# A change to a kernel

A Trainium2 kernel in raw Bass. Each change is traced through the code before it is run; then its result is given, and at the end why.

## The inputs

From the reference program:

~~~python
kernel_name = 'mk_gnn_resnorm_d1_gnn_r64_a62aba'
_drawn_inputs = setup_inputs
def setup_inputs(seed: int=0):
    np.random.seed(seed)
    _w = jnp.asarray
    def _rec_inputs():
        import jax
        import jax.numpy as jnp
        _gk = jax.random.key(seed)
        x = -0.0003713 + 1 * jax.random.normal(jax.random.fold_in(_gk, 1), (100000, 128), jnp.float32)
        src = jax.random.randint(jax.random.fold_in(_gk, 2), (50000,), 0, 100000, jnp.int32)
        dst = jnp.minimum((100000 * jax.random.uniform(jax.random.fold_in(_gk, 3), (50000,)) ** 2.0).astype(jnp.int32), 99999)
        _o = jnp.argsort(dst, stable=True)
        src = src[_o]
        dst = dst[_o]
        edge_attr_64 = 0.000155561 + 1.00019 * jax.random.normal(jax.random.fold_in(_gk, 11), (50000, 64), jnp.float32)
        return (x, src, dst, edge_attr_64)
    x, src, dst, edge_attr_64 = _rec_inputs()
    def _L0_gnn_setup():
        import jax, jax.numpy as jnp
        import numpy as np
        N, E, D, ED = (100000, 9375, 128, 64)
        RMS_EPS = 1.1920929e-07
        DEG_POWER = 0.5
        key = jax.random.key(seed)
        ks = jax.random.split(key, 12)
        s = 0.05
        return {'x': jax.random.normal(ks[0], (N, D), jnp.float32), 'edge_index': jax.random.randint(ks[1], (2, E), 0, N, jnp.int32), 'edge_attr': jax.random.normal(ks[2], (E, ED), jnp.float32), 'W1n': jax.random.normal(ks[3], (D, D), jnp.float32) * s, 'b1n': jnp.zeros((D,), jnp.float32), 'W2n': jax.random.normal(ks[4], (D, D), jnp.float32) * s, 'b2n': jnp.zeros((D,), jnp.float32), 'W1e': jax.random.normal(ks[5], (ED, D), jnp.float32) * s, 'b1e': jnp.zeros((D,), jnp.float32), 'W2e': jax.random.normal(ks[6], (D, D), jnp.float32) * s, 'b2e': jnp.zeros((D,), jnp.float32), 'gin_eps': jnp.float32(0.0), 'rms_w': jnp.ones((D,), jnp.float32)}
    _L0_gnn_all = _L0_gnn_setup()
    _L0_gnn_in = {k: v for k, v in _L0_gnn_all.items() if k in ('W1n', 'b1n', 'W2n', 'b2n', 'W1e', 'b1e', 'W2e', 'b2e', 'gin_eps', 'rms_w')}
    del _L0_gnn_all
    return {'x': x, 'src': src, 'dst': dst, 'edge_attr_64': edge_attr_64, 'L0_gnn_W1n': _L0_gnn_in['W1n'], 'L0_gnn_b1n': _L0_gnn_in['b1n'], 'L0_gnn_W2n': _L0_gnn_in['W2n'], 'L0_gnn_b2n': _L0_gnn_in['b2n'], 'L0_gnn_W1e': _L0_gnn_in['W1e'], 'L0_gnn_b1e': _L0_gnn_in['b1e'], 'L0_gnn_W2e': _L0_gnn_in['W2e'], 'L0_gnn_b2e': _L0_gnn_in['b2e'], 'L0_gnn_gin_eps': _L0_gnn_in['gin_eps'], 'L0_gnn_rms_w': _L0_gnn_in['rms_w']}
def setup_inputs(seed=0):
    import zlib
    import numpy as np
    out = dict(_drawn_inputs(seed))
    spreads = {'L0_gnn_b1n': (0.0, 0.413),
     'L0_gnn_b2n': (0.0, 0.1),
     'L0_gnn_b1e': (0.0, 2.0),
     'L0_gnn_b2e': (0.0, 2.0),
     'L0_gnn_rms_w': (1.0, 0.2)}
    factors = {'edge_attr_64': 6.833, 'L0_gnn_W1e': 6.826, 'L0_gnn_W2e': 5.415}
    for name, (base, spread) in spreads.items():
        noise = np.random.default_rng([zlib.crc32(name.encode()), seed]).standard_normal(out[name].shape)
        drawn = base * np.exp(spread * noise) if base else spread * noise
        out[name] = jnp.asarray(drawn.astype(out[name].dtype))
    for name, factor in factors.items():
        out[name] = (out[name] * factor).astype(out[name].dtype)
    return out
~~~

## The kernel

This version passes the check below. Parts that the changes do not touch are left out, as marked.

~~~python
import concourse.bass as bass
from concourse import mybir
from contextlib import ExitStack
class Count:
    def __init__(self, i, per, base, first=1, last=2):
        self.i, self.per, self.base, self.first, self.last = i, per, base, first, last
    def __add__(self, k):
        return Count(self.i, self.per, self.base + k, self.first, self.last)
    def __sub__(self, k):
        return Count(self.i, self.per, self.base - k, self.first, self.last)
    def __mul__(self, k):
        return Count(self.i, self.per * k, self.base * k, self.first, self.last)
    def __floordiv__(self, k):
        assert self.per % k == 0
        return Count(self.i, self.per // k, self.base // k, self.first, self.last)
    def below(self, limit):
        lo, hi = self.per * self.first + self.base, self.per * (self.last - 1) + self.base
        assert hi < limit or lo >= limit
        return hi < limit
    def value(self):
        return self.i * self.per + self.base if self.base >= 0 else self.i * self.per - -self.base
def build(nc, x, src, dst, edge_attr, W1n, b1n, W2n, b2n, W1e, b1e, W2e, b2e, gin_eps, rms_w, out):
    f32 = mybir.dt.float32
    bf16 = mybir.dt.bfloat16
    f16 = mybir.dt.float16
    i32 = mybir.dt.int32
    ALU = mybir.AluOpType
    ACT = mybir.ActivationFunctionType
    P = 128
    N, D = x.shape
    E, ED = edge_attr.shape
    RMS_EPS = 1.1920929e-07
    EPS_FLOOR = 1e-12
    LN_EPS = 1e-05
    TB = 4
    W = TB * P
    G = 7
    T = -(-E // (P * G * 2 * TB)) * G * 2 * TB
    TG = T // G
    SEG = P * TG
    BATCHES = T // TB
    GB = TG // TB
    PAIRS = BATCHES // 2
    REST = E - (G - 1) * SEG
    FULL_P, LAST_T = REST // TG, REST % TG
    assert 0 < FULL_P < P and 0 < LAST_T and TG % TB == 0 and BATCHES % 2 == 0
    NO_NODE = 2 * N
    XS = 34
    ER = 4
    SUMP = 4
    SPILL_LAG = 7
    CHUNK = 14
    STAGES = 3
    CHUNKS = T // CHUNK
    assert TG % CHUNK == 0 and T % CHUNK == 0
    DR = 4
    JOIN_STEP = 5
    JOIN_AT = 8
    ROWS = FULL_P // 32 * 32
    SKIP = 1000000.0
    BIG = 65536.0
    LOW = 2 * P
    HIGH = -(-N // LOW)
    HIGH += HIGH % 2
    CS = 4
    LISTS_AT, TURN_AT, JOINS_AT, OPS = 3, 36, 42, 2
    CHUNK_BITS = 2
    KCH = 1 << CHUNK_BITS
    KEYS = KCH * P
    HIGHS = -(-N // KEYS)
    DIGIT = 2048
    CANDS = -(-E // DIGIT)
    COLS = HIGHS + CANDS
    assert COLS <= W // 2 and 2 * HIGH <= HIGHS * KCH and HIGH <= W and DIGIT * CANDS < 65504
    assert E < 65504 and (N + P) * 2 < 2 ** 24
    NPP = N // P
    NREM = N - NPP * P
    BN = 16
    SPB = BN // TB
    BROWS = BN * P
    BLOCKS = -(-N // BROWS)
    LASTC = (N - (BLOCKS - 1) * BROWS) // P
    assert 0 < LASTC < BN and NREM
    STEPS = SPB * BLOCKS
    XR, AR = 4, 4
    RR, ZR = 4, 16
    OUT_LAG = 6
    OR = 4
    SPLIT = BLOCKS - 4
    ALONE = 128
    assert ALONE % (SPB * XR) == 0 and ALONE <= SPLIT * SPB
    agg_d = nc.dram_tensor("agg_scratch", (N + P, D), f32)
    agg_rows = agg_d[:, :]
    key_d = nc.dram_tensor("src_key_scratch", (T * P,), f16)
    spill_d = nc.dram_tensor("sums_scratch", (P, T, D), f32)
    with ExitStack() as ctx:
        def sb(name, shape, dt=f32):
            return ctx.enter_context(nc.sbuf_tensor(name, shape, dt))
        def sem(name):
            return ctx.enter_context(nc.semaphore(name))
        def sems(name, n):
            return [sem(f"{name}{i}") for i in range(n)]
        ident = sb("ident", [P, P])
        iota_i = sb("iota_i", [P, HIGH], i32)
        iota_h = sb("iota_h", [P, HIGH], f16)
        key_i = sb("key_i", [P, KCH], i32)
        key_no = sb("key_no", [P, KCH])
        iota_x = sb("iota_x", [P, COLS], f16)
        ones_b = sb("ones_b", [P, P], bf16)
        w1e = sb("w1e", [ED, D])
        w2e = sb("w2e", [D, D])
        w1n = sb("w1n", [D, D])
        w2n = sb("w2n", [D, D])
        b1e_c = sb("b1e_c", [D, 1])
        b1n_c = sb("b1n_c", [D, 1])
        rms_b = sb("rms_b", [P, D])
        eps1 = sb("eps1", [P, 1])
        eps_abs = sb("eps_abs", [P, 1])
        eps_sign = sb("eps_sign", [P, 1])
        eps_inv = sb("eps_inv", [P, 1])
        rms_eps = sb("rms_eps", [P, 1])
        ln_eps = sb("ln_eps", [P, 1])
        bias_r = sb("bias_r", [3, 2, D])
        bias_p = sb("bias_p", [3, 3, 2, D], bf16)
        bias = sb("bias", [P, 2, TB, D], bf16)
# ... lines 126 to 131 left out
        def sb(name, shape, dt=f32):
            return counting.enter_context(nc.sbuf_tensor(name, shape, dt))
# ... lines 134 to 139 left out
        def sb(name, shape, dt=f32):
            return listing.enter_context(nc.sbuf_tensor(name, shape, dt))
# ... lines 142 to 144 left out
        def sb(name, shape, dt=f32):
            return ctx.enter_context(nc.sbuf_tensor(name, shape, dt))
        staged = sb("staged", [P, STAGES, CHUNK, D])
        persistent, early = ctx, ctx.enter_context(ExitStack())
        def sb(name, shape, dt=f32):
            return early.enter_context(nc.sbuf_tensor(name, shape, dt))
# ... lines 151 to 171 left out
        tops_f = sb("tops_f", [1, G - 1])
        src_x = sb("src_x", [P, T], i32)
        src_top = sb("src_top", [P, T])
        cont = sb("cont", [P, T])
        length = sb("length", [P, T])
        deg = sb("deg", [P, DR, TB])
        root = sb("root", [P, 2, TB])
        ds = sb("ds", [P, 2, TB])
        digits = sb("digits", [P, KCH, COLS], f16)
        ea = sb("ea", [P, ER, 2 * TB, ED])
        highq = sb("highq", [P, ER, 2 * W], f16)
        stepping = early.enter_context(ExitStack())
        def sb(name, shape, dt=f32):
            return stepping.enter_context(nc.sbuf_tensor(name, shape, dt))
        steps = sb("steps", [P, CS, TB, LOW], f16)
        stepping.close()
        def sb(name, shape, dt=f32):
            return early.enter_context(nc.sbuf_tensor(name, shape, dt))
        picks = sb("picks", [P, 2, KCH, W], f16)
        summing = early.enter_context(ExitStack())
        def sb(name, shape, dt=f32):
            return summing.enter_context(nc.sbuf_tensor(name, shape, dt))
# ... lines 194 to 208 left out
        cand_len_i = sb("cand_len_i", [P, CANDS], i32)
        cand_low_i = sb("cand_low_i", [P, CANDS], i32)
        summing.close()
        def sb(name, shape, dt=f32):
            return early.enter_context(nc.sbuf_tensor(name, shape, dt))
        sums = sb("sums", [P, SUMP, 2 * TB, D])
        picked = sb("picked", [P, TB, COLS], f16)
        weights = sb("weights", [P, 2, TB, D])
        eaT = sb("eaT", [ED, 2, W])
        he = sb("he", [P, 2, W])
        msg = sb("msg", [P, 2, TB, D])
        early.close()
        def sb(name, shape, dt=f32):
            return persistent.enter_context(nc.sbuf_tensor(name, shape, dt))
        xn = sb("xn", [P, XR, BN, D])
# ... lines 224 to 244 left out
        ps = [ctx.enter_context(nc.psum_tensor(f"bank{i}", [P, 512], f32)) for i in range(8)]
# ... lines 246 to 288 left out
        first_picked = sem("first_picked")
        deg_picked = sem("deg_picked")
        deg_floored = sem("deg_floored")
        deg_ready = sem("deg_ready")
        root_ready = sem("root_ready")
        ds_ready = sem("ds_ready")
        eaT_done = sem("eaT_done")
        eaT_ready = sem("eaT_ready")
        h_done = sem("h_done")
        h_ready = sem("h_ready")
        m_done = sem("m_done")
        msg_ready = sem("msg_ready")
        weighed = sem("weighed")
# ... lines 302 to 340 left out
        def at(n):
            return n.value() if isinstance(n, Count) else n
        def need(eng, s, value):
            if isinstance(value, Count):
                assert value.per * value.first + value.base > 0
            if not (isinstance(value, int) and value <= 0):
                eng.wait_ge(s, at(value))
        def apart(eng, passed):
            eng.sem_inc(passed, 1)
        def run(eng, total, unroll, step, tail=0, peel=0):
            rounds = total // unroll - peel
            for n in range(unroll):
                step(n, n % unroll)
            with eng.Fori(1, rounds) as i:
                for u in range(unroll):
                    step(Count(i, unroll, u, 1, rounds), u)
            for n in range(rounds * unroll, total + tail):
                step(n, n % unroll)
# ... lines 359 to 361 left out
            def written(lo, hi):
                for n in range(lo, hi):
                    step(n, n % unroll)
            def looped(lo, hi):
                with eng.Fori(lo, hi) as i:
                    for u in range(unroll):
                        step(Count(i, unroll, u, lo, hi), u)
# ... lines 369 to 376 left out
        def solo(m):
            return m < ALONE if isinstance(m, int) else m.below(ALONE)
        def live(n, total):
            return not isinstance(n, int) or 0 <= n < total
        def late(B):
            return isinstance(B, int) and B >= BLOCKS - 2
        def scaled_steps(n, u, lag, near):
            if not isinstance(n, int) or n < STEPS + 4:
                return [(n - lag, u - lag)] if live(n - lag, STEPS) else []
            def reached(i):
                return min(STEPS + 4 - lag + 2 * (i - STEPS - 4), i - near)
            return [(m, m) for m in range(reached(n), min(reached(n + 1), STEPS))]
        def block_loads(B, ring):
            return (B // ring + 1 + (isinstance(B, int) and B == BLOCKS - 1)) * 16
        def ag_landed(B, slot):
            return block_loads(B, AR) - 16 * (slot == 0)
        def place(n, u):
            return n // SPB, (u // SPB) % XR, (u // SPB) % AR, (u % SPB) * TB
        ZERO_FIRST, ZERO_THEN = 8, 20
        ZERO_AHEAD = len(agg_zeroed)
        ZERO_TILES = -(-NPP // BN)
        ZERO_DMAS = ZERO_TILES + 2
        WEIGHTS = 8
        COUNTS = ((0, 1), (6, 7))
        def count_bank(b, j):
            return ps[COUNTS[b % 2][j // 2]][:, j % 2 * (W // 2):j % 2 * (W // 2) + COLS]
        DST_DMAS = G + 2
        ROW_BANKS = ((2, 3), (4, 5), (6, 7))
        def pair_rows(q):
            return max(0, min(2 * TB, LAST_T - q * 2 * TB)) if q * 2 < GB else 0
        def ea_dmas(q):
            return 1 if q * 2 >= GB else 3 if pair_rows(q) else 2
        def ea_loaded(b):
            q = b // 2
            return 16 * sum(ea_dmas(k) for k in range(q % ER, q + 1, ER))
        ag_zero = agg_d[0:NPP * P, :].rearrange("(p i) d -> p i d", p=P)
        def block_rows(t, B):
            lo, w = (N - BROWS * (B + 1), BN) if B < BLOCKS - 1 else (NREM, LASTC)
            return t[lo:lo + w * P, :].rearrange("(p i) d -> p i d", p=P)
        def store_step(eng, B, o, k):
            c, w = k * TB, min(TB, LASTC - k * TB)
            eng.wait_ge(fin_dve, SPB + k + 1)
            eng.wait_ge(fin_last, B * SPB + min(k + 1, SPB - 1))
            eng.dma_start(block_rows(out, B)[:, c:c + w, :], on[:, o, c:c + w, :]).then_inc(out_sent[o], 16)
        @block.sync
        def _(sp):
            def src_rows(lo, hi, s, n, landed):
                sp.dma_start(src_x[lo:hi, s * TG:s * TG + n],
                             bass.AP(src.tensor, (G - 1 - s) * SEG + lo * TG, [[TG, hi - lo], [1, n]])).then_inc(landed, 16)
# ... lines 426 to 432 left out
            def zero(first, last):
                for k in range(first, min(last, ZERO_TILES)):
                    c, w = k * BN, min(BN, NPP - k * BN)
                    need(sp, agg_zeroed[k % ZERO_AHEAD], 16 * (k // ZERO_AHEAD))
                    sp.dma_start(ag_zero[:, c:c + w, :], zeros[:, 0:w, :]).then_inc(agg_zeroed[k % ZERO_AHEAD], 16)
            zero(0, 2)
            for o, i in ((w1e[:, :], W1e), (w2e[:, :], W2e), (w1n[:, :], W1n), (w2n[:, :], W2n),
                         (b1e_c[:, :], b1e.rearrange("(p o) -> p o", o=1)),
                         (b1n_c[:, :], b1n.rearrange("(p o) -> p o", o=1)),
                         (rms_b[:, :], rms_w.rearrange("(o d) -> o d", o=1).partition_broadcast(P)),
                         (eps1[:, :], gin_eps.rearrange("(o d) -> o d", o=1).partition_broadcast(P))):
                sp.dma_start(o, i).then_inc(wts_in, 16)
            sp.dma_start(tops_i[:, :], bass.AP(dst.tensor, SEG - 1, [[SEG, 1], [SEG, G - 1]]),
                         allow_slow_non_contiguous=True).then_inc(tops_in, 16)
            sp.dma_start(cand_i[:, :], bass.AP(dst.tensor, 0, [[0, P], [DIGIT, CANDS]]),
                         allow_slow_non_contiguous=True).then_inc(cand_in, 16)
            for k, b2 in ((0, b2e), (1, b2n)):
                sp.dma_start(bias_r[:, k, :], b2.rearrange("(o d) -> o d", o=1).partition_broadcast(3)).then_inc(bias_in, 16)
# ... lines 451 to 454 left out
            def row_loads(q):
                need(sp, picks_ready, (q - ER + 1) * 2)
                sp.dma_start(highq[:, q % ER, :],
                             key_d[q * 2 * W:(q + 1) * 2 * W].rearrange("(o c) -> o c", o=1).partition_broadcast(P)
                             ).then_inc(highq_in[q % ER], 16)
            def edge_loads(q):
                s, first, v = q * 2 // GB, q * 2 * TB % TG, pair_rows(q)
                def rows(lo, hi, n):
                    sp.dma_start(ea[lo:hi, q % ER, 0:n, :].rearrange("p t d -> p (t d)"),
                                 bass.AP(edge_attr.tensor, ((G - 1 - s) * SEG + lo * TG + first) * ED,
                                         [[TG * ED, hi - lo], [1, n * ED]])).then_inc(ea_in[q % ER], 16)
                need(sp, eaT_done, (q - ER + 1) * 2)
                if s > 0:
# ... lines 468 to 473 left out
            def spill(q):
                sp.wait_ge(summed, (q + 1) * 2 * TB)
                need(sp, spilled[q % 2], 16 * (q // 2))
                sp.dma_start(spill_d[:, q * 2 * TB:(q + 1) * 2 * TB, :], sums[:, q % SUMP, :, :]).then_inc(spilled[q % 2], 16)
# ... lines 478 to 490 left out
            def load_block(tile, slot, whole, B, landed):
                if B == BLOCKS - 1:
                    sp.dma_start(tile[:, slot, 0:LASTC, :], block_rows(whole, B)).then_inc(landed, 16)
                    sp.dma_start(tile[0:NREM, slot, LASTC, :], whole[0:NREM, :]).then_inc(landed, 16)
                else:
                    sp.dma_start(tile[:, slot, :, :], block_rows(whole, B)).then_inc(landed, 16)
# ... lines 497 to 502 left out
            def wait_for_groups(B):
                groups = sp.value_load(thr_i[0:1, B:B + 1], min_val=16, max_val=16 * G)
                sp.wait_ge(group_done, groups)
# ... lines 506 to 535 left out
        def _(pool):
# ... lines 537 to 555 left out
            COUNT_LEAD = 16
            def gather(t):
                b, j = t // TB, t % TB
                if j == 0 and b < XS:
                    need(pool, counted, min(BATCHES, t - COUNT_LEAD))
                if j == 0 and b >= XS:
                    pool.wait_ge(msg_ready, b - XS + 1)
                if t == TG:
                    pool.wait_ge(src_rest, 16 * (G - 1))
                pool.indirect_dma_start(out=xs[:, b % XS, j, :], out_offset=None, in_=x,
                                        in_offset=bass.IndirectOffsetOnAxis(ap=src_x[:, t:t + 1], axis=0)
                                        ).then_inc(xs_in[b % XS], 16)
            def chunk_scatters(k):
                return 16 * sum(CHUNK - (c % (TG // CHUNK) == TG // CHUNK - 1) for c in range(k % STAGES, k + 1, STAGES))
            def reload(k):
                if k >= CHUNKS:
                    return
                for q in range(max(0, ((k + 1) * CHUNK - 1) // (2 * TB) - 1), ((k + 1) * CHUNK - 1) // (2 * TB) + 1):
                    pool.wait_ge(spilled[q % 2], 16 * (q // 2 + 1))
                if k >= STAGES:
                    pool.wait_ge(scattered[k % STAGES], chunk_scatters(k - STAGES))
                pool.dma_start(staged[:, k % STAGES, :, :], spill_d[:, k * CHUNK:(k + 1) * CHUNK, :]
                               ).then_inc(reloaded[k % STAGES], 16)
            def scatter(t):
                k, j = t // CHUNK, t % CHUNK
                if j == 0:
                    pool.wait_ge(reloaded[k % STAGES], 16 * (k // STAGES + 1))
                if j == CHUNK // 2:
                    reload(k + STAGES - 1)
                if t % TG == TG - 1:
                    return
                pool.indirect_dma_start(out=agg_rows,
                                        out_offset=bass.IndirectOffsetOnAxis(ap=sca_i[:, t:t + 1], axis=0),
                                        in_=staged[:, k % STAGES, j, :], in_offset=None,
                                        bounds_check=N - 1, oob_is_err=False).then_inc(scattered[k % STAGES], 16)
            def join(s):
                last = (s + 1) * TG // CHUNK - 1
                pool.wait_ge(joined_ready, s + 1)
                for k in range(last - STAGES + 2, last + 1):
                    pool.wait_ge(scattered[k % STAGES], chunk_scatters(k))
                if s == G - 1:
                    pool.wait_ge(scattered[(last - STAGES + 1) % STAGES], chunk_scatters(last - STAGES + 1))
                need(pool, group_done, 16 * s)
                pool.indirect_dma_start(out=agg_rows, out_offset=bass.IndirectOffsetOnAxis(ap=fin_i[:, s:s + 1], axis=0),
                                        in_=joined[:, s, :], in_offset=None, bounds_check=N + P - 1,
                                        oob_is_err=True, compute_op=ALU.add).then_inc(group_done, 16)
            def scatter_on(t):
                if t >= TG and t % TG == JOIN_AT:
                    join(t // TG - 1)
                scatter(t)
# ... lines 606 to 651 left out
        def _(act):
            def dst_rows(lo, hi, s, first, n):
                act.dma_start(dst_x[lo:hi, s, first:first + n],
                              bass.AP(dst.tensor, (G - 1 - s) * SEG + lo * TG + first - 1, [[TG, hi - lo], [1, n]])
                              ).then_inc(dst_in, 16)
# ... lines 657 to 663 left out
            act.wait_ge(consts, 4)
            act.activation(iota_h[:, :], iota_i[:, :], ACT.Copy).then_inc(iota_set, 1)
            act.wait_ge(src_parts, 1)
            act.activation(src_key[:, :], src_key_i[:, :], ACT.Copy).then_inc(src_cols, 1)
            act.activation(src_top[:, :], src_top_i[:, :], ACT.Copy).then_inc(src_cols, 1)
            act.wait_ge(high_turned, 1)
            act.activation(high_b[:, :], ps[2][0:BATCHES, :], ACT.Copy).then_inc(high_ready, 1)
            act.wait_ge(dst_in, DST_DMAS * 16)
            act.activation(dst_f[:, :, :], dst_x[:, :, :], ACT.Copy).then_inc(dst_set, 1)
            act.wait_ge(dst_cols, 1)
            act.wait_ge(iota_set, 1)
            def count_step(b, u):
                s = u % CS
                need(act, counted, b - CS + 1)
                for j in range(TB - 1):
                    act.activation(steps[:, s, j, :], iota_h[:, 0:LOW], ACT.Sign,
                                   bias=dst_step[:, bass.ds(at(b * TB + j), 1)]).then_inc(steps_ready, 1)
            run(act, BATCHES, CS, count_step)
            def take_inputs(b, u):
                act.wait_ge(eaT_done, at(b + 1))
                need(act, h_done, b - 1)
                act.activation(eaT[:, u % 2, :], ps[2][0:ED, :], ACT.Copy).then_inc(eaT_ready, 1)
            def edge_step(b):
                m, r = b - 3, (b - 3) % 2
                if 0 <= m < BATCHES:
                    act.wait_ge(root_ready, m + 1)
                    need(act, weighed, m - 1)
                    act.activation(ds[:, r, :], root[:, r, :], ACT.Copy, scale=eps_inv[:, 0:1]).then_inc(ds_ready, 1)
                if b < BATCHES:
                    act.wait_ge(h_done, b + 1)
                    need(act, m_done, b - 1)
                    act.activation(he[:, b % 2, :], ps[3][:, :], ACT.Relu, bias=b1e_c[:, 0:1]).then_inc(h_ready, 1)
                if 0 <= m < BATCHES:
                    act.wait_ge(msg_ready, m + 1)
                    act.wait_ge(ds_ready, m + 1)
                    need(act, summed, (m - 1) * TB)
                    for j in range(TB):
                        last = act.activation(weights[:, r, j, :], msg[:, r, j, :], ACT.Copy,
                                              scale=ds[:, r, j:j + 1])
                    last.then_inc(weighed, 1)
                if b + 1 < BATCHES:
                    take_inputs(b + 1, b + 1)
                m, r = b - 2, (b - 2) % 2
                if 0 <= m < BATCHES:
                    act.wait_ge(deg_ready, m + 1)
                    need(act, ds_ready, m - 1)
                    act.activation(root[:, r, :], deg[:, m % DR, :], ACT.Sqrt).then_inc(root_ready, 1)
                if b >= GB + JOIN_STEP and (b - JOIN_STEP) % GB == 0:
                    s = (b - JOIN_STEP) // GB - 1
                    act.wait_ge(tails_summed, s + 1)
                    act.activation(joined[:, s, :], ps[3][:, 0:D], ACT.Copy).then_inc(joined_ready, 1)
            act.wait_ge(eps_ready, 1)
            act.wait_ge(wts_in, 16 * WEIGHTS)
            take_inputs(0, 0)
            for b in range(BATCHES + JOIN_STEP + 1):
                edge_step(b)
            def root_variance(k, c):
                act.wait_ge(variance_ready, at(k + 1))
                need(act, rstd_ready, k - 1)
                act.activation(spread[:, c % 2, :], variance[:, c % 2, :], ACT.Sqrt, bias=ln_eps[:, 0:1],
                               scale=1.0 / D).then_inc(spread_ready, 1)
            def node_step(n, u):
                m, v, s = n - 6, (u - 6) % ZR, (u - 6) % 4
                if live(m, STEPS):
                    act.wait_ge(ssq_ready, at(m + 1))
                    need(act, z_ready, m - 3)
                    act.activation(rms[:, s, :], ssq[:, v // SPB, s * TB:s * TB + TB], ACT.Sqrt, bias=rms_eps[:, 0:1],
                                   scale=1.0 / D).then_inc(rms_ready, 1)
                m, s = n - 2, (u - 2) % 2
                if live(m, STEPS):
                    act.wait_ge(cT_done, at(m + 1))
                    need(act, hn_done, m - 1)
                    act.activation(cT[:, s, :], ps[s][:, :], ACT.Copy).then_inc(cT_ready, 1)
                m, s = n - 3, (u - 3) % 2
                if live(m, STEPS):
                    act.wait_ge(hn_done, at(m + 1))
                    need(act, o_done, m - 1)
                    act.activation(hn[:, s, :], ps[2 + s][:, :], ACT.Relu, bias=b1n_c[:, 0:1]).then_inc(hn_ready, 1)
                k, c = (n - 16) // SPB, ((u - 16) // SPB) % 4
                if u % SPB == 0 and live(k, BLOCKS) and not late(k):
# ... lines 744 to 772 left out
        def _(dve):
            done = [0]
            def link(ins):
                done[0] += 1
                ins.then_inc(dchain, 1)
                dve.wait_ge(dchain, done[0])
            dve.memset(dst_x[:, :, :], NO_NODE).then_inc(dst_padded, 1)
            dve.memset(zeros[:, :, :], 0.0).then_inc(zero_set, 1)
            dve.memset(ea[ROWS:P, :, :, :], 0.0).then_inc(ea_padded, 1)
            dve.memset(rms_eps[:, :], RMS_EPS)
            link(dve.memset(ln_eps[:, :], LN_EPS * RMS_EPS))
            def by_group(tile):
                return tile[:, :].rearrange("p (g t) -> p g t", t=TG)
# ... lines 786 to 874 left out
            def turned(k):
                for first, n in ((0, TB), (TB, G - TB)):
                    yield (slice(first, first + n),
                           ps[ROW_BANKS[k][first // TB]][:, 0:n * P].rearrange("p (g q) -> p g q", q=P))
            def make_joins():
# ... lines 880 to 956 left out
                yield
                dve.wait_ge(wts_in, 16 * WEIGHTS)
                link(dve.tensor_scalar(eps1[:, :], eps1[:, :], 1.0, None, ALU.add))
                yield
# ... lines 961 to 969 left out
                yield
                dve.reciprocal(eps_inv[:, :], eps1[:, :]).then_inc(eps_ready, 1)
                yield
            lists, joins = make_lists(), make_joins()
# ... lines 974 to 1003 left out
            def pick_column(b, c):
                return dve.tensor_scalar(picks[:, b % 2, c, :], highq[:, b // 2 % ER, b % 2 * W:(b % 2 + 1) * W], key_no[:, c:c + 1], None, ALU.is_equal)
            def pick_columns(b):
                dve.wait_ge(highq_in[0], 16)
                for c in range(KCH):
                    last = pick_column(b, c)
                last.then_inc(picks_ready, 1)
# ... lines 1011 to 1020 left out
            link(dve.tensor_scalar(digit_i[:, :, :], cnt_i[:, :, :], DIGIT - 1, None, ALU.bitwise_and))
            for half in range(2):
                dve.tensor_copy(digits[:, :, 0:HIGHS].rearrange("p (a f) h -> p f a h", f=2)[:, half, :, :],
                                digit_i[:, half, :].rearrange("p (h a) -> p a h", a=2))
            for c in range(KCH):
                last = dve.scalar_tensor_tensor(digits[:, c, HIGHS:COLS], cand_key[:, :], key_no[:, c:c + 1], cand_len[:, :],
                                                ALU.is_equal, ALU.mult)
            last.then_inc(digits_ready, 1)
            dve.memset(sums[:, SUMP - 1, 2 * TB - 1, :], 0.0)
            def degree(b, j):
                if j == 0:
                    dve.wait_ge(first_counted, b + 1)
                    need(dve, root_ready, b - DR + 1)
                if j == TB // 2:
                    dve.wait_ge(second_counted, b + 1)
                return dve.scalar_tensor_tensor(picked[:, j, :], iota_x[:, :], src_top[:, b * TB + j:b * TB + j + 1],
                                                count_bank(b, j), ALU.is_equal, ALU.mult,
                                                accum_out=deg[:, b % DR, j:j + 1])
            def floor_degrees(b):
                dve.wait_ge(deg_picked, b + 1)
                dve.scalar_tensor_tensor(deg[:, b % DR, :], deg[:, b % DR, :], 1.0, length[:, b * TB:(b + 1) * TB],
                                         ALU.max, ALU.mult).then_inc(deg_floored, 1)
            def invert_degrees(b):
                dve.wait_ge(deg_floored, b + 1)
                dve.reciprocal(deg[:, b % DR, :], deg[:, b % DR, :]).then_inc(deg_ready, 1)
            def sum_tile(b, j):
                t, q, k = b * TB + j, b // 2 % SUMP, b % 2 * TB + j
                if j == 0:
                    dve.wait_ge(weighed, b + 1)
                if k == 0 and b // 2 >= SUMP:
                    dve.wait_ge(spilled[b // 2 % 2], 16 * ((b // 2 - SUMP) // 2 + 1))
                    if b // 2 * 2 - 2 * SUMP + 2 in range(GB, BATCHES, GB):
                        dve.wait_ge(tails_summed, (b // 2 * 2 - 2 * SUMP + 2) // GB)
                need(dve, summed, t)
                dve.scalar_tensor_tensor(sums[:, q, k, :], sums[:, (q - (k == 0)) % SUMP, (k - 1) % (2 * TB), :],
                                         cont[:, t:t + 1], weights[:, b % 2, j, :],
                                         ALU.mult, ALU.add).then_inc(summed, 1)
            def messages(b):
                s = b % 2
                dve.wait_ge(xs_in[b % XS], (b // XS + 1) * 16 * TB)
                dve.wait_ge(m_done, b + 1)
                need(dve, weighed, b - 1)
                dve.tensor_tensor(msg[:, s, :, :].rearrange("p j d -> p (j d)"), ps[4 + s][:, :],
                                  xs[:, b % XS, :, :].rearrange("p j d -> p (j d)"), ALU.add).then_inc(msg_ready, 1)
            for b in range(BATCHES + 4):
                picking, found, mixed, adding = b + 1 < BATCHES, 0 <= b - 1 < BATCHES, 0 <= b - 2 < BATCHES, b >= 4
                if picking:
                    dve.wait_ge(highq_in[(b + 1) // 2 % ER], ((b + 1) // (2 * ER) + 1) * 16)
                    need(dve, second_counted, b)
                for c in range(3 + TB):
# ... lines 1071 to 1073 left out
                            column.then_inc(picks_ready, 1)
                    if found:
                        if c == 0:
                            degree(b - 1, 2)
                        if c == 1:
                            degree(b - 1, 3).then_inc(deg_picked, 1)
                        if c == 2:
                            floor_degrees(b - 1)
                        if c == 3:
                            invert_degrees(b - 1)
                    if b < BATCHES:
                        if c == 4:
                            degree(b, 0)
                        if c == 5:
                            degree(b, 1).then_inc(first_picked, 1)
                    if adding and 2 <= c < 2 + TB and (b - 4) * TB + c - 2 < T:
                        sum_tile(b - 4, c - 2)
# ... lines 1091 to 1095 left out
            def invert_spread(k, c):
                dve.wait_ge(spread_ready, at(k + 1))
                need(dve, fin_last, (k - 3) * SPB)
                dve.reciprocal(rstd[:, c, :], spread[:, c % 2, :]).then_inc(rstd_ready, 1)
            def set_offset(k, c):
                dve.wait_ge(rstd_ready, at(k + 1))
                dve.tensor_tensor(offset[:, c, :], neg_mean[:, c, :], rstd[:, c, :], ALU.mult
                                  ).then_inc(offset_ready, 1)
            def part_means(k, c):
                dve.wait_ge(parts_ready, at(k + 1))
                dve.scalar_tensor_tensor(between[:, c % 2, :], apart2[:, c % 2, :], 32.0, apart2[:, c % 2, :],
                                         ALU.mult, ALU.mult).then_inc(between_ready, 1)
                need(dve, fin_ready, (k - 3) * SPB)
                dve.tensor_scalar(neg_mean[:, c, :], mean2[:, c % 2, :], -0.5, None, ALU.mult
                                  ).then_inc(mean_ready, 1)
            def sum_parts(k, c):
                dve.wait_ge(between_ready, at(k + 1))
                dve.tensor_tensor(total[:, c % 2, :], between[:, c % 2, :], within[:, c % 2, :], ALU.add
                                  ).then_inc(total_ready, 1)
            def set_variance(k, c):
                dve.wait_ge(total_ready, at(k + 1))
                need(dve, spread_ready, k - 1)
                dve.scalar_tensor_tensor(variance[:, c % 2, :], ssq[:, c, :], LN_EPS, total[:, c % 2, :],
                                         ALU.mult, ALU.add).then_inc(variance_ready, 1)
            def chain(n, u, lag, phase, of_late, operation):
                k, c = (n - lag) // SPB, ((u - lag) // SPB) % 4
                if u % SPB == phase and live(k, BLOCKS) and late(k) == of_late:
                    operation(k, c)
# ... lines 1124 to 1209 left out
        def _(pe):
# ... lines 1211 to 1216 left out
            def count_step(b):
                s = b % CS
                for j in range(TB):
                    pe.wait_ge(high_hot, b * TB + j + 1)
                    pe.wait_ge(steps_ready, b * (TB - 1) + min(j + 1, TB - 1))
                    first, end = b == 0 and j == 0, b == BATCHES - 1 and j == TB - 1
                    for half in range(2):
                        last = pe.matmul(ps[half][:, 0:HIGH], steps[:, s, j, half * P:(half + 1) * P], oh_hi[:, s, j, :],
                                         start=first, stop=end)
                last.then_inc(counted, 1)
            def turn_rows():
                pe.wait_ge(high_ready, 1)
                pe.wait_ge(ends_ready, 1)
                for k in range(3):
                    for s in range(G):
                        last = pe.transpose(ps[ROW_BANKS[k][s // TB]][:, s % TB * P:(s % TB + 1) * P], rows_b[:, k, s, :],
                                            ident[:, :])
                last.then_inc(ends_turned, 1)
# ... lines 1235 to 1238 left out
            pe.wait_ge(cand_found, 1)
            pe.matmul(ps[2][:, 0:CANDS], ones_f[:, :], cand_own[:, :], start=True, stop=True).then_inc(cand_summed, 1)
            pe.wait_ge(cnt_ready, 1)
            pe.matmul(ps[4][:, 0:HIGH], change[:, :], cnt[:, 0, :], start=True, stop=False)
            pe.matmul(ps[4][:, 0:HIGH], corner[:, 0, :], cnt[:, 1, :], start=False, stop=True)
            pe.matmul(ps[5][:, 0:HIGH], change[:, :], cnt[:, 1, :], start=True, stop=False)
            pe.matmul(ps[5][:, 0:HIGH], corner[:, 1, :], cnt[:, 0, :], start=False, stop=True).then_inc(cnt_turned, 1)
            pe.wait_ge(wts_in, 16 * WEIGHTS)
            def pick_counts(b, s, half):
                pe.wait_ge(picks_ready, b + 1)
                need(pe, deg_picked if half else first_picked, b - 1)
                for tile in range(half * TB // 2, (half + 1) * TB // 2):
                    for c in range(KCH):
                        last = pe.matmul(count_bank(b, tile), picks[:, s, c, tile * P:(tile + 1) * P], digits[:, c, :],
                                         start=c == 0, stop=c == KCH - 1)
                last.then_inc(second_counted if half else first_counted, 1)
            def turn_inputs(b, u):
                pe.wait_ge(ea_in[b // 2 % ER], ea_loaded(b))
                for j in range(TB):
                    last = pe.transpose(ps[2][0:ED, j * P:(j + 1) * P], ea[:, b // 2 % ER, b % 2 * TB + j, :],
                                        ident[:, :])
                last.then_inc(eaT_done, 1)
            def edge_step(b, u):
                s, r = u % 2, (u - 1) % 2
                if live(b, BATCHES):
                    pe.wait_ge(eaT_ready, at(b + 1))
                    need(pe, h_ready, b)
                    need(pe, joined_ready, (b - 1 - JOIN_STEP) // GB)
                    pe.matmul(ps[3][:, :], w1e[:, :], eaT[:, s, :], start=True, stop=True).then_inc(h_done, 1)
                if live(b + 1, BATCHES):
                    turn_inputs(b + 1, u + 1)
                if live(b, BATCHES):
                    pick_counts(b, s, 0)
                if live(b - 1, BATCHES):
                    need(pe, msg_ready, b - 2)
                    pe.matmul(ps[4 + r][:, :], ones_b[:, :], bias[:, 0, :, :].rearrange("p j d -> p (j d)"),
                              start=True, stop=False)
                    pe.wait_ge(h_ready, at(b))
                    for j in range(TB):
                        last = pe.matmul(ps[4 + r][:, j * P:(j + 1) * P], he[:, r, j * P:(j + 1) * P], w2e[:, :],
                                         start=False, stop=j == TB - 1)
                    last.then_inc(m_done, 1)
                if b >= GB + JOIN_STEP and (b - JOIN_STEP) % GB == 0:
                    join_tails((b - JOIN_STEP) // GB - 1, b)
                if live(b, BATCHES):
                    pick_counts(b, s, 1)
            def join_tails(s, b):
                q, k = ((s + 1) * TG - 1) // (2 * TB) % SUMP, ((s + 1) * TG - 1) % (2 * TB)
                pe.wait_ge(summed, (s + 1) * TG)
                pe.wait_ge(h_ready, min(b + 1, BATCHES))
                pe.matmul(ps[3][:, 0:D], same[:, s, :], sums[:, q, k, :], start=True, stop=True
                          ).then_inc(tails_summed, 1)
# ... lines 1291 to 1297 left out
            pe.wait_ge(msg_ready, BATCHES)
            pe.wait_ge(deg_picked, BATCHES)
            pe.wait_ge(joined_ready, G)
            def node_step(n, u):
# ... lines 1302 to 1328 left out
                if live(m, STEPS):
                    pe.wait_ge(cT_ready, at(m + 1))
                    need(pe, hn_ready, m - 1)
                    pe.matmul(ps[2 + s][:, :], w1n[:, :], cT[:, s, :], start=True, stop=True).then_inc(hn_done, 1)
            run_nodes(pe, node_step, 4)
_INS = ['x', 'src', 'dst', 'edge_attr_64', 'L0_gnn_W1n', 'L0_gnn_b1n', 'L0_gnn_W2n', 'L0_gnn_b2n', 'L0_gnn_W1e',
        'L0_gnn_b1e', 'L0_gnn_W2e', 'L0_gnn_b2e', 'L0_gnn_gin_eps', 'L0_gnn_rms_w']
def kernel(**inputs):
# ... lines 1337 to 1342 left out
    for name in _INS:
# ... lines 1344 to 1346 left out
        args.append(nc.dram_tensor(f"in_{name}", a.shape, _mybir.dt.from_np(a.dtype), kind="ExternalInput").ap())
    out = nc.dram_tensor("out_0", arrays["in_x"].shape, _mybir.dt.float32, kind="ExternalOutput").ap()
# ... lines 1349 to 1352 left out
~~~

## The check

Each version is built for the chip and then run in the instruction-level simulator with its race detector on. The run must end, and the outputs must be finite and agree with the reference within bounds. A version can fail by a data race, a semaphore race, a deadlock, NaN or inf, wrong values, a read of memory that it has not written, or a refusal by the build. The simulator fills memory that was never written with NaN and refuses most reads of bytes that still belong to an earlier tile.

## Change 1, to the kernel above

~~~diff
--- before.py
+++ after.py
@@ -107,7 +107,7 @@
         key_no = sb("key_no", [P, KCH])
         iota_x = sb("iota_x", [P, COLS], f16)
         ones_b = sb("ones_b", [P, P], bf16)
-        w1e = sb("w1e", [ED, D])
+        w1e = sb("w1e", [2 * ED, D])
         w2e = sb("w2e", [D, D])
         w1n = sb("w1n", [D, D])
         w2n = sb("w2n", [D, D])
@@ -175,8 +175,8 @@
         cont = sb("cont", [P, T])
         length = sb("length", [P, T])
         deg = sb("deg", [P, DR, TB])
-        root = sb("root", [P, 2, TB])
-        ds = sb("ds", [P, 2, TB])
+        root = sb("root", [P, 2 * TB])
+        ds = sb("ds", [P, 2, 2 * TB])
         digits = sb("digits", [P, KCH, COLS], f16)
         ea = sb("ea", [P, ER, 2 * TB, ED])
         highq = sb("highq", [P, ER, 2 * W], f16)
@@ -212,9 +212,9 @@
         def sb(name, shape, dt=f32):
             return early.enter_context(nc.sbuf_tensor(name, shape, dt))
         sums = sb("sums", [P, SUMP, 2 * TB, D])
-        picked = sb("picked", [P, TB, COLS], f16)
+        picked = sb("picked", [P, 2, TB, COLS], f16)
         weights = sb("weights", [P, 2, TB, D])
-        eaT = sb("eaT", [ED, 2, W])
+        eaT = sb("eaT", [2 * ED, 2, W // 2])
         he = sb("he", [P, 2, W])
         msg = sb("msg", [P, 2, TB, D])
         early.close()
@@ -396,12 +396,14 @@
         ZERO_AHEAD = len(agg_zeroed)
         ZERO_TILES = -(-NPP // BN)
         ZERO_DMAS = ZERO_TILES + 2
-        WEIGHTS = 8
-        COUNTS = ((0, 1), (6, 7))
+        WEIGHTS = 9
+        COUNTS = (0, 1, 6)
         def count_bank(b, j):
-            return ps[COUNTS[b % 2][j // 2]][:, j % 2 * (W // 2):j % 2 * (W // 2) + COLS]
+            return ps[COUNTS[(2 * b + j // 2) % 3]][:, j % 2 * (W // 2):j % 2 * (W // 2) + COLS]
         DST_DMAS = G + 2
         ROW_BANKS = ((2, 3), (4, 5), (6, 7))
+        def h_bank(f):
+            return ps[7 if f else 3][:, 0:W // 2]
         def pair_rows(q):
             return max(0, min(2 * TB, LAST_T - q * 2 * TB)) if q * 2 < GB else 0
         def ea_dmas(q):
@@ -436,7 +438,7 @@
                     need(sp, agg_zeroed[k % ZERO_AHEAD], 16 * (k // ZERO_AHEAD))
                     sp.dma_start(ag_zero[:, c:c + w, :], zeros[:, 0:w, :]).then_inc(agg_zeroed[k % ZERO_AHEAD], 16)
             zero(0, 2)
-            for o, i in ((w1e[:, :], W1e), (w2e[:, :], W2e), (w1n[:, :], W1n), (w2n[:, :], W2n),
+            for o, i in ((w1e[0:ED, :], W1e), (w1e[ED:2 * ED, :], W1e), (w2e[:, :], W2e), (w1n[:, :], W1n), (w2n[:, :], W2n),
                          (b1e_c[:, :], b1e.rearrange("(p o) -> p o", o=1)),
                          (b1n_c[:, :], b1n.rearrange("(p o) -> p o", o=1)),
                          (rms_b[:, :], rms_w.rearrange("(o d) -> o d", o=1).partition_broadcast(P)),
@@ -682,32 +684,35 @@
             def take_inputs(b, u):
                 act.wait_ge(eaT_done, at(b + 1))
                 need(act, h_done, b - 1)
-                act.activation(eaT[:, u % 2, :], ps[2][0:ED, :], ACT.Copy).then_inc(eaT_ready, 1)
+                act.activation(eaT[:, u % 2, :], ps[2][:, 0:W // 2], ACT.Copy).then_inc(eaT_ready, 1)
             def edge_step(b):
                 m, r = b - 3, (b - 3) % 2
-                if 0 <= m < BATCHES:
-                    act.wait_ge(root_ready, m + 1)
-                    need(act, weighed, m - 1)
-                    act.activation(ds[:, r, :], root[:, r, :], ACT.Copy, scale=eps_inv[:, 0:1]).then_inc(ds_ready, 1)
                 if b < BATCHES:
                     act.wait_ge(h_done, b + 1)
                     need(act, m_done, b - 1)
-                    act.activation(he[:, b % 2, :], ps[3][:, :], ACT.Relu, bias=b1e_c[:, 0:1]).then_inc(h_ready, 1)
+                    for f in range(2):
+                        last = act.activation(he[:, b % 2, :].rearrange("p (a f e) -> p f a e", f=2, e=P)[:, f, :, :],
+                                              h_bank(f).rearrange("p (a e) -> p a e", e=P), ACT.Relu, bias=b1e_c[:, 0:1])
+                    last.then_inc(h_ready, 1)
+                if 0 <= m < BATCHES and r == 0:
+                    q = m // 2
+                    act.wait_ge(deg_ready, q + 1)
+                    need(act, ds_ready, q)
+                    act.activation(root[:, :], deg[:, m % DR:m % DR + 2, :].rearrange("p b j -> p (b j)"), ACT.Sqrt
+                                   ).then_inc(root_ready, 1)
+                    act.wait_ge(root_ready, q + 1)
+                    need(act, weighed, m - 2)
+                    act.activation(ds[:, q % 2, :], root[:, :], ACT.Copy, scale=eps_inv[:, 0:1]).then_inc(ds_ready, 1)
                 if 0 <= m < BATCHES:
                     act.wait_ge(msg_ready, m + 1)
-                    act.wait_ge(ds_ready, m + 1)
+                    act.wait_ge(ds_ready, m // 2 + 1)
                     need(act, summed, (m - 1) * TB)
                     for j in range(TB):
                         last = act.activation(weights[:, r, j, :], msg[:, r, j, :], ACT.Copy,
-                                              scale=ds[:, r, j:j + 1])
+                                              scale=ds[:, m // 2 % 2, r * TB + j:r * TB + j + 1])
                     last.then_inc(weighed, 1)
                 if b + 1 < BATCHES:
                     take_inputs(b + 1, b + 1)
-                m, r = b - 2, (b - 2) % 2
-                if 0 <= m < BATCHES:
-                    act.wait_ge(deg_ready, m + 1)
-                    need(act, ds_ready, m - 1)
-                    act.activation(root[:, r, :], deg[:, m % DR, :], ACT.Sqrt).then_inc(root_ready, 1)
                 if b >= GB + JOIN_STEP and (b - JOIN_STEP) % GB == 0:
                     s = (b - JOIN_STEP) // GB - 1
                     act.wait_ge(tails_summed, s + 1)
@@ -1030,19 +1035,21 @@
             def degree(b, j):
                 if j == 0:
                     dve.wait_ge(first_counted, b + 1)
-                    need(dve, root_ready, b - DR + 1)
+                    need(dve, root_ready, (b - DR) // 2 + 1)
                 if j == TB // 2:
                     dve.wait_ge(second_counted, b + 1)
-                return dve.scalar_tensor_tensor(picked[:, j, :], iota_x[:, :], src_top[:, b * TB + j:b * TB + j + 1],
+                return dve.scalar_tensor_tensor(picked[:, b % 2, j, :], iota_x[:, :], src_top[:, b * TB + j:b * TB + j + 1],
                                                 count_bank(b, j), ALU.is_equal, ALU.mult,
                                                 accum_out=deg[:, b % DR, j:j + 1])
+            def pair_degrees(b):
+                return deg[:, (b - 1) % DR:(b - 1) % DR + 2, :].rearrange("p b j -> p (b j)")
             def floor_degrees(b):
                 dve.wait_ge(deg_picked, b + 1)
-                dve.scalar_tensor_tensor(deg[:, b % DR, :], deg[:, b % DR, :], 1.0, length[:, b * TB:(b + 1) * TB],
+                dve.scalar_tensor_tensor(pair_degrees(b), pair_degrees(b), 1.0, length[:, (b - 1) * TB:(b + 1) * TB],
                                          ALU.max, ALU.mult).then_inc(deg_floored, 1)
             def invert_degrees(b):
-                dve.wait_ge(deg_floored, b + 1)
-                dve.reciprocal(deg[:, b % DR, :], deg[:, b % DR, :]).then_inc(deg_ready, 1)
+                dve.wait_ge(deg_floored, b // 2 + 1)
+                dve.reciprocal(pair_degrees(b), pair_degrees(b)).then_inc(deg_ready, 1)
             def sum_tile(b, j):
                 t, q, k = b * TB + j, b // 2 % SUMP, b % 2 * TB + j
                 if j == 0:
@@ -1077,9 +1084,9 @@
                             degree(b - 1, 2)
                         if c == 1:
                             degree(b - 1, 3).then_inc(deg_picked, 1)
-                        if c == 2:
+                        if c == 2 and b % 2 == 0:
                             floor_degrees(b - 1)
-                        if c == 3:
+                        if c == 3 and b % 2 == 0:
                             invert_degrees(b - 1)
                     if b < BATCHES:
                         if c == 4:
@@ -1246,7 +1253,7 @@
             pe.wait_ge(wts_in, 16 * WEIGHTS)
             def pick_counts(b, s, half):
                 pe.wait_ge(picks_ready, b + 1)
-                need(pe, deg_picked if half else first_picked, b - 1)
+                need(pe, first_picked if half else deg_picked, b if half else b - 1)
                 for tile in range(half * TB // 2, (half + 1) * TB // 2):
                     for c in range(KCH):
                         last = pe.matmul(count_bank(b, tile), picks[:, s, c, tile * P:(tile + 1) * P], digits[:, c, :],
@@ -1254,8 +1261,9 @@
                 last.then_inc(second_counted if half else first_counted, 1)
             def turn_inputs(b, u):
                 pe.wait_ge(ea_in[b // 2 % ER], ea_loaded(b))
-                for j in range(TB):
-                    last = pe.transpose(ps[2][0:ED, j * P:(j + 1) * P], ea[:, b // 2 % ER, b % 2 * TB + j, :],
+                for j in range(0, TB, 2):
+                    last = pe.transpose(ps[2][:, j // 2 * P:(j // 2 + 1) * P],
+                                        ea[:, b // 2 % ER, b % 2 * TB + j:b % 2 * TB + j + 2, :].rearrange("p t d -> p (t d)"),
                                         ident[:, :])
                 last.then_inc(eaT_done, 1)
             def edge_step(b, u):
@@ -1264,7 +1272,10 @@
                     pe.wait_ge(eaT_ready, at(b + 1))
                     need(pe, h_ready, b)
                     need(pe, joined_ready, (b - 1 - JOIN_STEP) // GB)
-                    pe.matmul(ps[3][:, :], w1e[:, :], eaT[:, s, :], start=True, stop=True).then_inc(h_done, 1)
+                    for f in range(2):
+                        last = pe.matmul(h_bank(f), w1e[f * ED:(f + 1) * ED, :], eaT[f * ED:(f + 1) * ED, s, :],
+                                         start=True, stop=True)
+                    last.then_inc(h_done, 1)
                 if live(b + 1, BATCHES):
                     turn_inputs(b + 1, u + 1)
                 if live(b, BATCHES):
~~~

### Trace

1. Hunks in order, with T=392, TG=56, BATCHES=98, GB=14, HIGHS=196, CANDS=25, COLS=221.
 - `w1e` becomes [128, D].
 - `root` becomes [P, 8]; `ds` becomes [P, 2, 8].
 - `picked` gains a ring of 2; `eaT` becomes [128, 2, 256].
 - `WEIGHTS` 9; `COUNTS` (0, 1, 6) indexed by half-batch; `h_bank` uses banks 3 and 7.
 - SP loads W1e twice.
 - ACT: `take_inputs` reads 128 partitions of bank 2; Relu is split in two; root and ds run once per pair, with new counts on `deg_ready`, `root_ready`, `ds_ready`.
 - DVE: `degree` wait and `picked` index; `floor_degrees` and `invert_degrees` per pair.
 - PE: waits in `pick_counts`, two-tile transposes, two matmuls with K=64.

2. Weights. The list holds nine transfers, each adding 16 to `wts_in`, and ACT, DVE and PE wait for `16 * WEIGHTS` = 144. Both halves of `w1e` have landed before `h_done` work. The count agrees.

3. Transposes. `ea[:, slot, t:t+2, :].rearrange("p t d -> p (t d)")` is [128, 128], so output partition 64f+d holds feature d of tile 2a+f, at columns a*128+e. The bank is filled in columns 0:256 by j=0 and j=2, and ACT copies exactly `ps[2][:, 0:W // 2]`. Are partitions 64-127 of `eaT` written before use? Yes, by that copy, and PE waits for `eaT_ready` b+1. Reuse of bank 2 by `turn_inputs(b+1)` follows the same wait in `edge_step(b)`. Slot reuse has `need(act, h_done, b - 1)`, which covers batch b-2. `ea_loaded(b)` counts the whole pair, so both tiles are present.

4. Two matmuls. For f=1, `w1e[64:128]` and `eaT[64:128, s, :]` both start at partition 64, a legal row tile according to the Trainium skill's TensorE page. Do the row tiles 0 and 64 share a bank? The PSUM page warns that different row tiles may not access one bank together; here f=0 goes to bank 3 and f=1 to bank 7. Matmuls complete in program order, so `h_done` on the second covers both. Relu: `h_bank(f)` column (a, e) is tile 2a+f, and `"p (a f e) -> p f a e"` puts it at tile 2a+f of `he`. The layout is the one `he[:, r, j * P:...]` expects.

5. Bank 7 and bank 3 reuse. Next batch's matmuls wait `h_ready` b, which is raised by the second Relu. Join: at b=19, `join_tails(0, 19)` waits `h_ready` 20, then b=20 waits `joined_ready` 14//14=1. Before the edge loop, bank 7 holds turned rows for DVE. Its new first writer is `edge_step(0)`, earlier than the old batch 1 counts. PE has by then waited `cnt_ready`, and `eaT_ready` 1 needs ACT's wait on `eps_ready`, raised at the end of `make_joins`. Some lines of `make_joins` are left out, but the printed raise comes after its earlier reads in DVE's FIFO. After the loop, PE at b=98 has waited `h_ready` 98, so node work may take bank 7.

6. Count banks. Half h=2b+half uses bank (0,1,6)[h%3]; the previous user is h-3.
 - b=1: half 0 is h=2, bank 6, no previous count; half 1 is h=3, bank 0, previous is batch 0 half 0, wait `first_picked` 1.
 - b=2: half 0 is h=4, bank 1, previous is batch 0 half 1, wait `deg_picked` 1; half 1 is h=5, bank 6, previous is batch 1 half 0, wait `first_picked` 2.
 - b=97: h=194, bank 6, previous h=191 is batch 95 half 1, wait `deg_picked` 96.
 Each wait names exactly the previous reader. Each half owns a bank alone, two tiles at columns 0 and 256, each group finished before the next starts; 256+221=477 fits 512.

7. Pair degrees. `found` with even b runs b=2,4,...,98, so `floor_degrees` gets 1,3,...,97: 49 calls. For b=1, slots 0:2 and length columns 0:8; for b=3, slots 2:4; for b=97, slots 0:2 and columns 384:392. `deg_picked` b+1 covers all eight sums. `deg_floored` wait for 97 is 49. Closed.

8. Reuse of `deg`. `degree(4, 0)` waits `root_ready` 1, the root of batches 0 and 1; `degree(5, 0)` also 1; `degree(6, 0)` waits 2; b=3 gives 0 and is skipped. All match the pair that owned the slot.

9. The per-batch wait of `floor_degrees` is gone for even batches. Does a rewrite of `picked` lose its order? `picked[b%2, j]` was last written in batch b-2. For b=5, `degree(5, 0)` is in iteration 5 and the floor of iteration 4 waited `deg_picked` 4, which includes batch 3. For b=6, iteration 6 waits `deg_picked` 6 before c=4. `degree(5, 2)` comes in iteration 6 at c=0, still behind iteration 4's wait. The ring of 2 suffices.

10. ACT root and ds. m=0 (b=3): `deg_ready` 1, Sqrt, wait `root_ready` 1, Copy to `ds[:, 0]`. m=2: `ds_ready` 1 frees `root`. m=4 (q=2) overwrites `ds[:, 0]` of batches 0 and 1, with `weighed` 2. m=96: `deg_ready` 49, `ds_ready` 49 afterwards. m=97 reads `ds[:, 0, 4:8]` with `ds_ready` 49. The scale slice is [P, 1] and in range.

11. Deadlock. DVE iteration n needs ACT step n-1 at the most (root of the pair containing n-4, weights of n-4). ACT step n-1 needs PE step n-1's first matmuls, DVE iteration n-2 for degrees, and messages. PE step n-1 needs `picks_ready` n, `first_picked` n-1 and `deg_picked` n-2, all from DVE iteration n-2, and `eaT_ready` n from ACT step n-2. Checked at n=4: ACT step 3 needs `deg_ready` 1 from DVE iteration 2, which needs `second_counted` 2 from PE step 1. Every edge goes to an earlier step or to earlier work of the same step. The join's `summed` 56 comes from DVE iteration 17 while PE is at step 19.

12. Space and aliasing. `picked` +1768, `ds` +32, `eaT` -2048 bytes. From the end of picks, `eaT` moves from 22272-26368 to 24032-26080 (plus 32 for `ds`), inside its old byte range, so earlier tenants there, tiles on all partitions, were already ordered for ACT's first write. `he` moves down 256 and is written later than `eaT`. The larger `picked` is written by DVE after its own setup. Node-phase tiles reuse these bytes behind left-out waits; the 32-byte shift there cannot be traced, and no printed line opposes it.

13. Weighing. No fault was found in counts, layouts or bank order. The riskiest new access is PE's first write of bank 7, closed by `act.wait_ge(eps_ready, 1)` and `pe.wait_ge(cnt_ready, 1)`. The left-over doubt is the shifted aliasing. The forecast is a pass.

Verdict before the run: it passes the check (chance of passing: 84 in 100).

### Result

The version passed the check.

## Why change 1 passed

A near version failed with a data race:

~~~text
PsumBankConflict: PSUM bank conflict (core 0): Activation READ(bank2) and the earlier PE WRITE(bank2) both use PSUM bank 2, partitions 0-31, and nothing orders them: the earlier instruction is PE instruction #820 and engine Activation is only synchronized with PE instructions through #818.
Prior Instruction I-16997 :  PE Matmult out=[dt.float32@bank2_set+128:[[512, 128], [1, 128]]] in=[dt.float32@ident_set:[[128, 128], [1, 128]], dt.float32@ea_set+384:[[2048, 128], [1, 128]]] start_tensor_calc=True stop_tensor_calc=True is_transpose=True tile_size=(128, 128) tile_position=(0, 0)  update:S[eaT_done]++1
[cut]
~~~

From that version to this one:

~~~diff
--- before.py
+++ after.py
@@ -398,11 +398,11 @@
         ZERO_DMAS = ZERO_TILES + 2
         WEIGHTS = 9
-        COUNTS = ((0, 1), (6, 7))
+        COUNTS = (0, 1, 6)
         def count_bank(b, j):
-            return ps[COUNTS[b % 2][j // 2]][:, j % 2 * (W // 2):j % 2 * (W // 2) + COLS]
+            return ps[COUNTS[(2 * b + j // 2) % 3]][:, j % 2 * (W // 2):j % 2 * (W // 2) + COLS]
         DST_DMAS = G + 2
         ROW_BANKS = ((2, 3), (4, 5), (6, 7))
         def h_bank(f):
-            return ps[2][:, W // 2:W] if f else ps[3][:, 0:W // 2]
+            return ps[7 if f else 3][:, 0:W // 2]
         def pair_rows(q):
             return max(0, min(2 * TB, LAST_T - q * 2 * TB)) if q * 2 < GB else 0
@@ -1254,5 +1254,5 @@
             def pick_counts(b, s, half):
                 pe.wait_ge(picks_ready, b + 1)
-                need(pe, deg_picked if half else first_picked, b - 1)
+                need(pe, first_picked if half else deg_picked, b if half else b - 1)
                 for tile in range(half * TB // 2, (half + 1) * TB // 2):
                     for c in range(KCH):
~~~

The easiest break is an ACT read of an `edge_step` result that shares a bank with PE's next transposes. PE issues the two W1e matmuls, raises `h_done` on the second, then runs `turn_inputs(b + 1, u + 1)` into bank 2. ACT's Relu waits `act.wait_ge(h_done, b + 1)` and `need(act, m_done, b - 1)`, and the second names an older PE instruction, so neither covers those transposes.

In the near version `h_bank(1)` was `ps[2][:, W // 2:W]`, so that Relu read bank 2 while the transposes behind `h_done` wrote its columns 0:256. The message shows this: the write at `bank2_set+128` is the second transpose (#820). ACT is synchronized through #818, most likely the `h_done` matmul. Disjoint columns do not help: the message counts bank 2 and partitions 0-31, and the PSUM page guards by bank × quadrant.

Here `return ps[7 if f else 3][:, 0:W // 2]` leaves only transposes in bank 2 during the edge loop. ACT reads them after `eaT_done`, and PE rewrites them after `eaT_ready`.

Bank 7 had to be freed from the counts. `COUNTS = (0, 1, 6)` gives half-batch h the bank of h-3, and `need(pe, first_picked if half else deg_picked, b if half else b - 1)` names that reader. For b=2, half 1 is h=5 on bank 6, last read as h=2, and `first_picked` 2 covers it. Bank 7's earlier DVE reads are in left-out lines; `eps_ready` closes them if they come before its raise, as the pass suggests.

The trace in hindsight. The forecast was right. Steps 3 to 6 decided it: bank 2 is handed over by `eaT_done` and `eaT_ready`, h uses banks 3 and 7, and each count half waits for the reader of h-3. The recount agrees, also at h=194 against h=191.

Step 12 is false in "the 32-byte shift there": 32 bytes is the shift only up to `picked`. `weights` and `eaT` start 1792 bytes later, and `he` and `msg` 256 earlier.

Step 5 rests partly on left-out lines of `make_joins`, and step 12 on left-out node-phase waits. The pass settles both doubts for the simulator only; it does not settle the chip.

To carry over. When a matmul result is moved into another PSUM bank, list what PE writes to that bank after the increment its reader waits for, even at other columns. When a ring of count banks shrinks, recompute which reader last held each bank and check that the wait names it.
